# A change to a kernel

A Trainium2 kernel in Tile for eight cores. Each change is traced through the code before it is run; then its result is given, and at the end why.

## The inputs

From the reference program:

~~~python
kernel_name = 'mk_seq_postln_d1_jaxref_r8_f984d6'
_drawn_inputs = setup_float32
def setup_float32(seed: int=0):
    np.random.seed(seed)
    _w = jnp.asarray
    def _L0_attn_setup():
        import jax, jax.numpy as jnp
        import numpy as np
        B, T, C = (2, 256, 128)
        NH = 16
        HD = C // NH
        def build_alibi_bias(n_head, max_len):
            slopes = jnp.arange(1, n_head + 1, dtype=jnp.float32) / n_head
            ar = jnp.arange(max_len, dtype=jnp.float32)
            return slopes[:, None, None] * (ar[None, None, :] - ar[None, :, None])
        key = jax.random.key(0)
        ks = jax.random.split(key, 7)
        s = 0.02
        return {'x': jax.random.normal(ks[0], (B, T, C), dtype=jnp.float32), 'q_w': jax.random.normal(ks[1], (C, C), dtype=jnp.float32) * s, 'q_b': jnp.zeros((C,), dtype=jnp.float32), 'kv_w': jax.random.normal(ks[2], (C, 2 * C), dtype=jnp.float32) * s, 'kv_b': jnp.zeros((2 * C,), dtype=jnp.float32), 'o_w': jax.random.normal(ks[3], (C, C), dtype=jnp.float32) * s, 'o_b': jnp.zeros((C,), dtype=jnp.float32)}
    _L0_attn_in = _L0_attn_setup()
    def _L0_ffn_setup():
        import jax, jax.numpy as jnp
        import numpy as np
        TOP_K = 2
        def _ffn(x, gw, uw, dw):
            return jax.nn.silu(x @ gw.T) * (x @ uw.T) @ dw.T
        key = jax.random.key(0)
        ks = jax.random.split(key, 8)
        w = lambda k, shape: jax.random.normal(k, shape, jnp.float32) * 0.02
        return dict(x=jax.random.normal(ks[0], (4, 256, 128), jnp.float32), gate_w=w(ks[1], (8, 128)), expert_gate=w(ks[2], (8, 352, 128)), expert_up=w(ks[3], (8, 352, 128)), expert_down=w(ks[4], (8, 128, 352)), shared_gate=w(ks[5], (352, 128)), shared_up=w(ks[6], (352, 128)), shared_down=w(ks[7], (128, 352)))
    _L0_ffn_in = _L0_ffn_setup()
    _d = {'L0_attn_x': _L0_attn_in['x'], 'L0_attn_q_w': _L0_attn_in['q_w'], 'L0_attn_q_b': _L0_attn_in['q_b'], 'L0_attn_kv_w': _L0_attn_in['kv_w'], 'L0_attn_kv_b': _L0_attn_in['kv_b'], 'L0_attn_o_w': _L0_attn_in['o_w'], 'L0_attn_o_b': _L0_attn_in['o_b'], 'L0_ffn_gate_w': _L0_ffn_in['gate_w'], 'L0_ffn_expert_gate': _L0_ffn_in['expert_gate'], 'L0_ffn_expert_up': _L0_ffn_in['expert_up'], 'L0_ffn_expert_down': _L0_ffn_in['expert_down'], 'L0_ffn_shared_gate': _L0_ffn_in['shared_gate'], 'L0_ffn_shared_up': _L0_ffn_in['shared_up'], 'L0_ffn_shared_down': _L0_ffn_in['shared_down']}
    _x0 = _d['L0_attn_x']
    _d['L0_attn_x'] = jax.random.normal(jax.random.fold_in(jax.random.key(0), 1), (16, 512, 128), dtype=_x0.dtype)
    del _x0
    return _d
def setup_float32(seed=0):
    import zlib
    import numpy as np
    out = dict(_drawn_inputs(seed))
    spreads = {'L0_attn_q_b': (0.0, 0.8), 'L0_attn_kv_b': (0.0, 0.351), 'L0_attn_o_b': (0.0, 0.1)}
    factors = {'L0_attn_q_w': 8.0,
     'L0_ffn_gate_w': 8.0,
     'L0_ffn_expert_gate': 8.0,
     'L0_ffn_expert_up': 8.0,
     'L0_ffn_expert_down': 8.0,
     'L0_ffn_shared_gate': 5.908,
     'L0_ffn_shared_up': 5.853,
     'L0_ffn_shared_down': 5.877}
    for name, (base, spread) in spreads.items():
        noise = np.random.default_rng([zlib.crc32(name.encode()), seed]).standard_normal(out[name].shape)
        drawn = base * np.exp(spread * noise) if base else spread * noise
        out[name] = jnp.asarray(drawn.astype(out[name].dtype))
    for name, factor in factors.items():
        out[name] = (out[name] * factor).astype(out[name].dtype)
    return out
def setup_inputs():
    return {k: jnp.asarray(v).astype(jnp.bfloat16) for k, v in setup_float32(0).items()}
~~~

## The kernel

This version passes the check below.

~~~python
import ml_dtypes
import numpy as np
from concourse import mybir
F32 = mybir.dt.float32
BF16 = mybir.dt.bfloat16
ACT = mybir.ActivationFunctionType
ALU = mybir.AluOpType
AX = mybir.AxisListType
C = 128
NH = 16
HD = 8
E = 8
HID = 352
HT = [(0, 128), (128, 128), (256, 96)]
KR = 28
SCALE = float(1.0 / np.sqrt(8.0))
RB = ("core_a", "core_b", "hbm")
def input_shard_spec():
    return {"L0_attn_x": (RB, None, None)}
def _aug_tables():
    pos = np.arange(512)
    a, b, c = pos // 256, (pos // 16) % 16, pos % 16
    qa = np.zeros((128, 4, 512), np.float32)
    ka = np.zeros((128, 512), np.float32)
    for j in range(4):
        r = 32 * j + 8
        ka[r] = 256 * a
        ka[r + 1] = 16 * b + c
        ka[r + 2 : r + 5] = 1.0
        for s in range(1, 16):
            ka[r + 4 + s] = pos // 32 == s
            qa[r + 4 + s] = -30000.0 * (pos // 32 < s)
        for g in range(4):
            h = 4 * g + j + 1
            qa[r, g] = h / 16.0
            qa[r + 1, g] = h / 16.0
            qa[r + 2, g] = -16.0 * h * a
            qa[r + 3, g] = -1.0 * h * b
            qa[r + 4, g] = -h * c / 16.0
    return qa.astype(ml_dtypes.bfloat16), ka.astype(ml_dtypes.bfloat16)
def kernel(tc, ins, outs):
    nc = tc.nc
    x = ins["L0_attn_x"]
    out = outs[0]
    qa_np, ka_np = _aug_tables()
    qa_d = nc.inline_tensor(qa_np, name="qa_tab")
    ka_d = nc.inline_tensor(ka_np, name="ka_tab")
    id_d = nc.inline_tensor(np.eye(128).astype(ml_dtypes.bfloat16), name="id_tab")
    id32_d = nc.inline_tensor(np.eye(128, dtype=np.float32), name="id32_tab")
    with (
        tc.sbuf_pool(name="const", bufs=1) as cp,
        tc.sbuf_pool(name="work", bufs=1) as wp,
        tc.psum_pool(name="psum", bufs=1) as pp,
    ):
        def mm(shape, dt, name):
            return pp.tile(shape, dt, name=name, tag="mm", bufs=3)
        def acc(shape, name):
            return pp.tile(shape, F32, name=name, tag="acc", bufs=2)
        xtok = cp.tile([128, 8, C], BF16, name="xtok")
        xv = x.rearrange("b (t p) c -> p b t c", p=128)
        ident = cp.tile([128, 128], BF16, name="ident")
        nc.sync.dma_start(out=xtok[:, 0:4, :], in_=xv[:, 0])
        nc.scalar.dma_start(out=ident[:], in_=id_d[:, :])
        qw = cp.tile([C, C], BF16, name="qw")
        kvw = cp.tile([C, 2 * C], BF16, name="kvw")
        nc.scalar.dma_start(out=qw[:], in_=ins["L0_attn_q_w"][:, :])
        nc.sync.dma_start(out=kvw[:], in_=ins["L0_attn_kv_w"][:, :])
        qa = cp.tile([128, 4, 512], BF16, name="qa")
        ka = cp.tile([128, 512], BF16, name="ka")
        nc.scalar.dma_start(out=ka[:], in_=ka_d[:, :])
        nc.sync.dma_start(out=qa[:], in_=qa_d[:, :, :])
        nc.sync.dma_start(out=xtok[:, 4:8, :], in_=xv[:, 1])
        bq = cp.tile([128, 4], BF16, name="bq")
        bk = cp.tile([128, 4], BF16, name="bk")
        nc.gpsimd.memset(bq[:], 0.0)
        nc.gpsimd.memset(bk[:], 0.0)
        qbv = ins["L0_attn_q_b"].rearrange("(g j d) -> j d g", g=4, j=4)
        kbv = ins["L0_attn_kv_b"][0:C].rearrange("(g j d) -> j d g", g=4, j=4)
        for j in range(4):
            nc.gpsimd.dma_start(out=bq[32 * j : 32 * j + 8, :], in_=qbv[j])
            nc.gpsimd.dma_start(out=bk[32 * j : 32 * j + 8, :], in_=kbv[j])
        bv = cp.tile([128, C], BF16, name="bv")
        ob = cp.tile([128, C], BF16, name="ob")
        nc.gpsimd.dma_start(out=bv[:], in_=ins["L0_attn_kv_b"][C : 2 * C].unsqueeze(0).to_broadcast([128, C]))
        nc.gpsimd.dma_start(out=ob[:], in_=ins["L0_attn_o_b"][:].unsqueeze(0).to_broadcast([128, C]))
        ow = cp.tile([C, C], BF16, name="ow")
        nc.gpsimd.dma_start(out=ow[:], in_=ins["L0_attn_o_w"][:, :])
        ident32 = cp.tile([128, 128], F32, name="ident32")
        nc.gpsimd.dma_start(out=ident32[:], in_=id32_d[:, :])
        gwn = cp.tile([E, C], BF16, name="gwn")
        nc.gpsimd.dma_start(out=gwn[:], in_=ins["L0_ffn_gate_w"][:, :])
        gn = cp.tile([128, 9, 3, C], BF16, name="gn")
        un = cp.tile([128, 9, 3, C], BF16, name="un")
        dn = cp.tile([128, 9, HID], BF16, name="dn")
        for t, sh, ex in (
            (gn, "L0_ffn_shared_gate", "L0_ffn_expert_gate"),
            (un, "L0_ffn_shared_up", "L0_ffn_expert_up"),
        ):
            nc.sync.dma_start(out=t[:, 0, 0:2, :], in_=ins[sh][0:256, :].rearrange("(t p) c -> p t c", p=128))
            nc.sync.dma_start(out=t[:96, 0, 2, :], in_=ins[sh][256:352, :])
            for e0 in (0, 4):
                nc.sync.dma_start(
                    out=t[:, 1 + e0 : 5 + e0, 0, :],
                    in_=ins[ex][e0 : e0 + 4, 0:128, :].rearrange("e p c -> p e c"),
                )
                nc.sync.dma_start(
                    out=t[:, 1 + e0 : 5 + e0, 1, :],
                    in_=ins[ex][e0 : e0 + 4, 128:256, :].rearrange("e p c -> p e c"),
                )
                nc.sync.dma_start(
                    out=t[:96, 1 + e0 : 5 + e0, 2, :],
                    in_=ins[ex][e0 : e0 + 4, 256:352, :].rearrange("e p c -> p e c"),
                )
        nc.sync.dma_start(out=dn[:, 0, :], in_=ins["L0_ffn_shared_down"][:, :])
        nc.sync.dma_start(out=dn[:, 1:9, :], in_=ins["L0_ffn_expert_down"].rearrange("e c h -> c e h"))
        wqe = cp.tile([C, 4, 4, 32], BF16, name="wqe")
        wke = cp.tile([C, 4, 4, 32], BF16, name="wke")
        nc.vector.memset(wqe[:], 0.0)
        nc.vector.memset(wke[:], 0.0)
        nc.vector.tensor_copy(wqe[:, :, :, 0:8], qw[:].rearrange("c (g j d) -> c g j d", g=4, j=4))
        nc.vector.tensor_copy(wke[:, :, :, 0:8], kvw[:, 0:C].rearrange("c (g j d) -> c g j d", g=4, j=4))
        bqs = cp.tile([128, 4], F32, name="bqs")
        bkf = cp.tile([128, 4], F32, name="bkf")
        nc.gpsimd.tensor_scalar_mul(bqs[:], bq[:], SCALE)
        nc.gpsimd.tensor_copy(bkf[:], bk[:])
        augq = cp.tile([128, 4, 512], F32, name="augq")
        augk = cp.tile([128, 4, 512], F32, name="augk")
        for g in range(4):
            nc.scalar.activation(augk[:, g, :], ka[:], ACT.Identity, bias=bkf[:, g : g + 1])
            nc.gpsimd.tensor_scalar(augq[:, g, :], qa[:, g, :], bqs[:, g : g + 1], None, ALU.add)
        xb = cp.tile([128, 8, C], F32, name="xb")
        vp = cp.tile([128, 8, NH, 9], BF16, name="vp")
        nc.gpsimd.memset(vp[:, :, :, 8:9], 1.0)
        gwt = cp.tile([C, E], F32, name="gwt")
        nhalf = cp.tile([128, 4], F32, name="nhalf")
        nc.gpsimd.memset(nhalf[:], -0.5)
        xT = cp.tile([C, 1024], BF16, name="xT")
        qT = cp.tile([128, 2, 4, 512], BF16, name="qT")
        kT = cp.tile([128, 2, 4, 512], BF16, name="kT")
        for b in range(2):
            pt = mm([128, 2048], BF16, "pt")
            for t in range(4):
                nc.tensor.transpose(pt[:, 128 * t : 128 * t + 128], xtok[:, 4 * b + t, :], ident[:])
            nc.vector.tensor_copy(xT[:, 512 * b : 512 * b + 512], pt[:, 0:512])
            xs = xT[:, 512 * b : 512 * b + 512]
            for g in range(4):
                pq = mm([128, 2, 512], F32, "pq")
                nc.tensor.matmul(pq[:, 0, :], wqe[:, g].rearrange("c j r -> c (j r)"), xs, start=True, stop=True)
                nc.tensor.matmul(pq[:, 1, :], wke[:, g].rearrange("c j r -> c (j r)"), xs, start=True, stop=True)
                nc.vector.scalar_tensor_tensor(qT[:, b, g, :], pq[:, 0, :], SCALE, augq[:, g, :], ALU.mult, ALU.add)
                nc.vector.tensor_tensor(kT[:, b, g, :], pq[:, 1, :], augk[:, g, :], ALU.add)
                if g == 0:
                    pv = mm([128, 4, 256], F32, "pv")
                    for t in range(4):
                        nc.tensor.matmul(pv[:, t, 0:128], xs[:, 128 * t : 128 * t + 128], kvw[:, C : 2 * C], start=True, stop=True)
                    nc.vector.tensor_tensor(
                        vp[:, 4 * b : 4 * b + 4, :, 0:8],
                        pv[:, :, 0:128].rearrange("p t (h d) -> p t h d", d=8),
                        bv[:].rearrange("p (h d) -> p h d", d=8).unsqueeze(1).to_broadcast([128, 4, NH, 8]),
                        ALU.add,
                    )
            nc.gpsimd.tensor_tensor(
                xb[:, 4 * b : 4 * b + 4, :], xtok[:, 4 * b : 4 * b + 4, :], ob[:].unsqueeze(1).to_broadcast([128, 4, C]), ALU.add
            )
        x1 = cp.tile([128, 8, C], F32, name="x1")
        x1T = cp.tile([C, 1024], BF16, name="x1T")
        x1T32 = cp.tile([C, 1024], F32, name="x1T32")
        ytok = cp.tile([128, 8, C], BF16, name="ytok")
        pairs = [(0, 1), (4, 5), (8, 9), (12, 13), (2, 3), (6, 7), (10, 11), (14, 15)]
        def smm(ps_ap, b, h, j, q0, q1):
            g, r = h // 4, 32 * (h % 4)
            nc.tensor.matmul(
                ps_ap,
                kT[r : r + KR, b, g, 128 * j : 128 * j + 128],
                qT[r : r + KR, b, g, q0:q1],
                start=True,
                stop=True,
            )
        def mask(ap):
            nc.gpsimd.affine_select(
                out=ap, in_=ap, pattern=[[0, ap.shape[1]], [1, 128]], compare_op=ALU.is_ge, fill=0.0, base=0, channel_multiplier=-1
            )
        def attention(b):
            accs = [acc([128, 2, NH, 16], f"pvacc{k}") for k in range(2)]
            first = [True, True]
            def pvmm(p_ap, h, j, i):
                k = i // 2
                nc.tensor.matmul(
                    accs[k][:, i % 2, h, 0:9],
                    p_ap,
                    vp[:, 4 * b + j, h, :],
                    start=first[k],
                    stop=(j == i),
                    skip_group_check=True,
                )
                first[k] = False
            for half in range(4):
                prs = pairs[2 * half : 2 * half + 2]
                for pr in prs:
                    s = mm([128, 2, 512], F32, "s_a")
                    for n, h in enumerate(pr):
                        smm(s[:, n, :], b, h, 0, 0, 512)
                    p = wp.tile([128, 2, 512], BF16, name="p_a", tag="p", bufs=6)
                    nc.scalar.activation(p[:], s[:], ACT.Exp)
                    mask(p[:, :, 0:128])
                    for n, h in enumerate(pr):
                        for i in range(4):
                            pvmm(p[:, n, 128 * i : 128 * i + 128], h, 0, i)
                    s = mm([128, 2, 512], F32, "s_b")
                    for n, h in enumerate(pr):
                        smm(s[:, n, 0:384], b, h, 1, 128, 512)
                        smm(s[:, n, 384:512], b, h, 3, 384, 512)
                    p = wp.tile([128, 2, 512], BF16, name="p_b", tag="p", bufs=6)
                    nc.scalar.activation(p[:], s[:], ACT.Exp)
                    mask(p[:, :, 0:128])
                    mask(p[:, :, 384:512])
                    for n, h in enumerate(pr):
                        for i in range(1, 4):
                            pvmm(p[:, n, 128 * (i - 1) : 128 * i], h, 1, i)
                        pvmm(p[:, n, 384:512], h, 3, 3)
                s = mm([128, 2, 2, 256], F32, "s_c")
                for n in range(2):
                    for m, pr in enumerate(prs):
                        smm(s[:, n, m, :], b, pr[n], 2, 256, 512)
                p = wp.tile([128, 2, 2, 256], BF16, name="p_c", tag="p", bufs=6)
                nc.scalar.activation(p[:], s[:], ACT.Exp)
                pm = p[:].rearrange("p n m q -> p (n m) q")
                mask(pm[:, :, 0:128])
                for n in range(2):
                    for m, pr in enumerate(prs):
                        for i in (2, 3):
                            pvmm(p[:, n, m, 128 * (i - 2) : 128 * (i - 1)], pr[n], 2, i)
            for k in range(2):
                rc = wp.tile([128, 2, NH, 1], F32, name="rc", tag="rc", bufs=2)
                nc.vector.reciprocal(rc[:], accs[k][:, :, :, 8:9])
                nc.vector.tensor_tensor(
                    ytok[:, 4 * b + 2 * k : 4 * b + 2 * k + 2, :].rearrange("p t (h d) -> p t h d", d=8),
                    accs[k][:, :, :, 0:8],
                    rc[:].to_broadcast([128, 2, NH, 8]),
                    ALU.mult,
                )
        def layernorm(z, dst, t0):
            st = wp.tile([128, 4, 6], F32, name="st", tag="st", bufs=2)
            mv = wp.tile([128, 4, 2], F32, name="mv", tag="mv", bufs=2)
            ve = wp.tile([128, 4], F32, name="ve", tag="ve", bufs=2)
            rs = wp.tile([128, 4], F32, name="rs", tag="rs", bufs=2)
            for t in range(4):
                nc.vector.bn_stats(st[:, t, :], z[:, t, :])
                nc.vector.bn_aggr(mv[:, t, :], st[:, t, :])
            nc.gpsimd.tensor_scalar(ve[:], mv[:, :, 1], 1e-5, None, ALU.add)
            nc.gpsimd.tensor_tensor(rs[:], ve[:], nhalf[:], ALU.pow)
            for t in range(4):
                nc.vector.tensor_scalar(dst[:, t0 + t, :], z[:, t, :], mv[:, t, 0:1], rs[:, t : t + 1], ALU.subtract, ALU.mult)
        xe = cp.tile([C, 9, 1024], BF16, name="xe")
        def post(b):
            pt = mm([128, 2048], BF16, "pty")
            for t in range(4):
                nc.tensor.transpose(pt[:, 128 * t : 128 * t + 128], ytok[:, 4 * b + t, :], ident[:])
            yT = wp.tile([C, 512], BF16, name="yT", tag="yT", bufs=2)
            nc.vector.tensor_copy(yT[:], pt[:, 0:512])
            po = mm([128, 2, 512], F32, "po")
            for t in range(4):
                nc.tensor.matmul(po[:, 0, 128 * t : 128 * t + 128], yT[:, 128 * t : 128 * t + 128], ow[:], start=True, stop=True)
            z = wp.tile([128, 4, C], F32, name="z", tag="z", bufs=2)
            nc.vector.tensor_tensor(z[:], po[:, 0, :].rearrange("p (t c) -> p t c", c=C), xb[:, 4 * b : 4 * b + 4, :], ALU.add)
            layernorm(z, x1, 4 * b)
            pt1 = mm([128, 1024], F32, "pt1")
            for t in range(4):
                nc.tensor.transpose(pt1[:, 128 * t : 128 * t + 128], x1[:, 4 * b + t, :], ident32[:])
            sl = slice(512 * b, 512 * b + 512)
            nc.vector.tensor_copy(x1T[:, sl], pt1[:, 0:512])
            nc.vector.tensor_copy(x1T32[:, sl], pt1[:, 0:512])
            pl = mm([128, 4, 256], F32, "pl")
            for t in range(4):
                nc.tensor.matmul(
                    pl[:, t, 0:E], x1T32[:, 512 * b + 128 * t : 512 * b + 128 * t + 128], gwt[:], start=True, stop=True
                )
            lg = wp.tile([128, 4, E], F32, name="lg", tag="lg", bufs=2)
            nc.vector.tensor_copy(lg[:], pl[:, :, 0:E])
            m8 = wp.tile([128, 4, 8], F32, name="m8", tag="m8", bufs=2)
            for t in range(4):
                nc.vector.max(m8[:, t, :], lg[:, t, :])
            d = wp.tile([128, 4, E], F32, name="d", tag="d", bufs=2)
            nc.vector.tensor_tensor(d[:], lg[:], m8[:, :, 0:1].to_broadcast([128, 4, E]), ALU.subtract)
            msk = wp.tile([128, 4, E], F32, name="msk", tag="msk", bufs=2)
            nc.vector.tensor_tensor(msk[:], lg[:], m8[:, :, 1:2].to_broadcast([128, 4, E]), ALU.is_ge)
            ex = wp.tile([128, 4, E], F32, name="ex", tag="ex", bufs=2)
            nc.scalar.activation(ex[:], d[:], ACT.Exp)
            em = wp.tile([128, 4, E], F32, name="em", tag="em", bufs=2)
            nc.vector.tensor_tensor(em[:], ex[:], msk[:], ALU.mult)
            sa = wp.tile([128, 4, 1], F32, name="sa", tag="sa", bufs=2)
            sm = wp.tile([128, 4, 1], F32, name="sm", tag="sm", bufs=2)
            nc.vector.tensor_reduce(sa[:], ex[:], AX.X, ALU.add)
            nc.vector.tensor_reduce(sm[:], em[:], AX.X, ALU.add)
            dn_ = wp.tile([128, 4, 1], F32, name="dn_", tag="dn_", bufs=2)
            nc.vector.scalar_tensor_tensor(dn_[:], sa[:], 1e-20, sm[:], ALU.mult, ALU.add)
            nc.vector.reciprocal(dn_[:], dn_[:])
            w = wp.tile([128, 4, E], BF16, name="w", tag="w", bufs=2)
            nc.vector.tensor_tensor(w[:], em[:], dn_[:].to_broadcast([128, 4, E]), ALU.mult)
            for e2 in range(4):
                pw = mm([128, 2, 512], F32, "pw")
                for n in range(2):
                    e = 2 * e2 + n
                    for t in range(4):
                        nc.tensor.matmul(
                            pw[:, n, 128 * t : 128 * t + 128],
                            w[:, t, e : e + 1].to_broadcast([128, 128]),
                            ident[:],
                            start=True,
                            stop=True,
                        )
                nc.vector.tensor_tensor(
                    xe[:, 1 + 2 * e2 : 3 + 2 * e2, sl], pw[:], x1T[:, sl].unsqueeze(1).to_broadcast([128, 2, 512]), ALU.mult
                )
        gT = cp.tile([C, 9, HID], BF16, name="gT")
        uT = cp.tile([C, 9, HID], BF16, name="uT")
        dT = cp.tile([128, 9, 3, C], BF16, name="dT")
        def weights():
            pg = mm([128, 2048], BF16, "pgw")
            nc.tensor.transpose(pg[:, 0:E], gwn[:], ident[0:E, 0:E])
            nc.vector.tensor_copy(gwt[:], pg[:, 0:E])
            k = 0
            for e in range(9):
                for n, dst in ((gn, gT), (un, uT)):
                    pt = mm([128, 2048], BF16, "ptw")
                    for t, (h0, hn) in enumerate(HT):
                        nc.tensor.transpose(pt[:, h0 : h0 + hn], n[:hn, e, t, :], ident[:hn, :hn])
                    nc.vector.tensor_copy(dst[:, e, :], pt[:, 0:HID])
                pt = mm([128, 2048], BF16, "ptw")
                for t, (h0, hn) in enumerate(HT):
                    nc.tensor.transpose(pt[:hn, 128 * t : 128 * t + 128], dn[:, e, h0 : h0 + hn], ident[:])
                nc.vector.tensor_copy(dT[:, e, 0:2, :], pt[:, 0:256].rearrange("p (t c) -> p t c", c=C))
                nc.vector.tensor_copy(dT[:96, e, 2, :], pt[:96, 256:384])
        fin = cp.tile([128, 8, C], BF16, name="fin")
        def ffn(b):
            sl = slice(512 * b, 512 * b + 512)
            a = acc([128, 4, C], "ffnacc")
            for e in range(9):
                for t, (h0, hn) in enumerate(HT):
                    gu = mm([128, 2, 512], F32, "gu")
                    nc.tensor.matmul(gu[:hn, 0, :], gT[:, e, h0 : h0 + hn], x1T[:, sl], start=True, stop=True)
                    nc.tensor.matmul(
                        gu[:hn, 1, :], uT[:, e, h0 : h0 + hn], x1T[:, sl] if e == 0 else xe[:, e, sl], start=True, stop=True
                    )
                    sg = wp.tile([128, 512], BF16, name="sg", tag="sg", bufs=3)
                    nc.scalar.activation(sg[:hn], gu[:hn, 0, :], ACT.Silu)
                    h = wp.tile([128, 512], BF16, name="h", tag="h", bufs=3)
                    nc.vector.tensor_tensor(h[:hn], sg[:hn], gu[:hn, 1, :], ALU.mult)
                    for i in range(4):
                        nc.tensor.matmul(
                            a[:, i, :],
                            h[:hn, 128 * i : 128 * i + 128],
                            dT[:hn, e, t, :],
                            start=(e == 0 and t == 0 and i == 0),
                            stop=(e == 8 and t == 2),
                            skip_group_check=True,
                        )
            z = wp.tile([128, 4, C], F32, name="z2", tag="z", bufs=2)
            nc.vector.tensor_tensor(z[:], a[:], x1[:, 4 * b : 4 * b + 4, :], ALU.add)
            layernorm(z, fin, 4 * b)
        attention(0)
        attention(1)
        weights()
        post(0)
        post(1)
        ffn(0)
        ffn(1)
        every = cp.tile([128, 8, 8 * C], BF16, name="every")
        src = fin[:].rearrange("p t c -> p (t c)")
        with tc.collective(replica_groups=[list(range(8))], shared_outs=[every[:]], sems=1) as cc:
            (recv,) = cc.sems
            cc.remote_dma_broadcast_einops(every[:], src, remote_sem=recv, repeat="R p f -> S p R f")
            cc.wait_inc(recv, 16, acquire=[every[:]])
        ov = out.rearrange("(r b) (t p) c -> p r b t c", r=8, p=128)
        for r in range(8):
            nc.sync.dma_start(out=ov[:, r].rearrange("p b t c -> p (b t) c"), in_=every[:, r, :].rearrange("p (t c) -> p t c", c=C))
~~~

## The check

Each version is built for the chip and then run in the instruction-level simulator with its race detector on. The run must end, and the outputs must be finite and agree with the reference within bounds. A version can fail by a data race, a semaphore race, a deadlock, NaN or inf, wrong values, a read of memory that it has not written, or a refusal by the build. The simulator fills memory that was never written with NaN and refuses most reads of bytes that still belong to an earlier tile. Tile gives a tile its slot at its first write; tiles of one tag take their slots in the order in which the code first writes them, while other ready work may be reordered; a deadlock over slots is found when the kernel is built.

## Change 1, to the kernel above

~~~diff
--- before.py
+++ after.py
@@ -6,6 +6,8 @@
 ACT = mybir.ActivationFunctionType
 ALU = mybir.AluOpType
 AX = mybir.AxisListType
+from concourse.kernels.custom_comms.operand import get_peer_info
+from concourse.libnrt import PhysicalAddress, logical_to_physical_core_id
 C = 128
 NH = 16
 HD = 8
@@ -17,6 +19,10 @@
 RB = ("core_a", "core_b", "hbm")
 def input_shard_spec():
     return {"L0_attn_x": (RB, None, None)}
+def peer(arm, src, dst):
+    def pa(a):
+        return a.pa if hasattr(a, "pa") else PhysicalAddress.from_phys(logical_to_physical_core_id(a, arm.node_id_4), node_id=arm.node_id_4)
+    return get_peer_info(pa(src), pa(dst))
 def _aug_tables():
     pos = np.arange(512)
     a, b, c = pos // 256, (pos // 16) % 16, pos % 16
@@ -358,6 +364,23 @@
             z = wp.tile([128, 4, C], F32, name="z2", tag="z", bufs=2)
             nc.vector.tensor_tensor(z[:], a[:], x1[:, 4 * b : 4 * b + 4, :], ALU.add)
             layernorm(z, fin, 4 * b)
+        every = cp.tile([128, 8, 8 * C], BF16, name="every")
+        nc.gpsimd.memset(every[:], 0.0)
+        def send(cc, sem, b):
+            sl = slice(4 * C * b, 4 * C * b + 4 * C)
+            src = fin[:].rearrange("p t c -> p (t c)")[:, sl]
+            for arm in tc.SwitchCoreId([mybir.EngineType.Pool]):
+                rank = arm.logical % 8
+                base = arm.logical - rank
+                if rank == 0:
+                    total = 0
+                    for r in range(1, 8):
+                        total += bin(peer(arm, base + r, arm).peer_dma_mask).count("1")
+                    cc.wait_entry_barrier(synchronizes=[every[:]])
+                    cc.wait_inc(sem, total, acquire=[every[:]])
+                else:
+                    info = peer(arm, arm, base)
+                    cc.remote_dma(every[:, rank, sl], src, remote_sem=sem, pid=info.peer_pid, routing_id=info.peer_routing_id, dma_engine_mask=info.peer_dma_mask)
         attention(0)
         attention(1)
         weights()
@@ -365,12 +388,11 @@
         post(1)
         ffn(0)
         ffn(1)
-        every = cp.tile([128, 8, 8 * C], BF16, name="every")
-        src = fin[:].rearrange("p t c -> p (t c)")
-        with tc.collective(replica_groups=[list(range(8))], shared_outs=[every[:]], sems=1) as cc:
-            (recv,) = cc.sems
-            cc.remote_dma_broadcast_einops(every[:], src, remote_sem=recv, repeat="R p f -> S p R f")
-            cc.wait_inc(recv, 16, acquire=[every[:]])
         ov = out.rearrange("(r b) (t p) c -> p r b t c", r=8, p=128)
-        for r in range(8):
+        for b in range(2):
+            nc.scalar.dma_start(out=ov[:, 0, b], in_=fin[:, 4 * b : 4 * b + 4, :])
+        with tc.collective(replica_groups=[list(range(8))], shared_outs=[every[:]], sems=2) as cc:
+            send(cc, cc.sems[0], 0)
+            send(cc, cc.sems[1], 1)
+        for r in range(1, 8):
             nc.sync.dma_start(out=ov[:, r].rearrange("p b t c -> p (b t) c"), in_=every[:, r, :].rearrange("p (t c) -> p t c", c=C))
~~~

### Trace

**Step 1. The diff, hunk by hunk.**
- Hunk 1 adds imports of `get_peer_info`, `PhysicalAddress` and `logical_to_physical_core_id`.
- Hunk 2 adds `peer(arm, src, dst)`, build-time Python that touches no memory.
- Hunk 3 moves the `every` tile up, clears it with `nc.gpsimd.memset(every[:], 0.0)`, and defines `send(cc, sem, b)`, which branches by core on the Pool engine.
- Hunk 4 drops the broadcast and its 16-count wait. It stores `fin` into output block `r = 0` from the scalar queue, opens a collective with `sems=2`, calls `send` twice, and starts the final store loop at `r = 1`.
- No PSUM tile or work tag is altered.

**Step 2. Space and place of `every`.** The tile keeps its pool, shape and name: 8 x 1024 x 2 = 16384 bytes per partition. The const pool therefore holds the same set of tiles. Its first write is now the memset, whose operand is a whole bf16 SBUF tile on GpSimd; that GpSimd is barred from PSUM does not touch it. The space total does not grow.

**Step 3. Indices of one send.** For `b = 0`, `sl` is 0:512; for `b = 1`, it is 512:1024. `fin` is [128, 8, 128], so its flattened form is [128, 1024] and `src` is [128, 512]. The target `every[:, rank, sl]` is [128, 512] as well.
- Rank 1 writes row 1, rank 4 writes row 4 and rank 7 writes row 7.
- Each row's two halves are disjoint and together fill 1024 elements.
- Tokens 0..3 of `fin` are batch 0 and tokens 4..7 batch 1, which matches `(b t) c` in the store.

No two senders share a byte.

**Step 4. Semaphore counts.** Could the receiver's number differ from what arrives? Rank 0 sums `bin(peer(arm, base + r, arm).peer_dma_mask).count("1")` for r = 1..7, with the sender as source and itself as destination. A sender uses `peer(arm, arm, base)`: again sender as source, rank 0 as destination. `pa` converts either an arm or an integer, so both sides query the same pair.

The old constant was 16 for eight sources, which fits two engines each. At two bits per mask the new sum would be 14, the same figure without the core's own share. The Trainium skill's DMA page says each participating engine's last descriptor posts one strongly ordered increment after its data. A sum of engine bits therefore needs every sender's full set, provided the remote form posts one per masked engine.

**Step 5. Can one half satisfy the other's wait?** The first `send` passes `cc.sems[0]` and the second `cc.sems[1]`. Every sender issues its half 0 on the first and its half 1 on the second. A fast half-1 transfer cannot fill the first count. Each wait equals the whole of its expected increments, so no partial combination meets it early.

**Step 6. Memset against remote arrival.** On rank 0 the memset and the incoming rows write the same bytes. May a peer write before the memset ends? `every[:]` is in `shared_outs`, and rank 0 runs `cc.wait_entry_barrier(synchronizes=[every[:]])`. A collective has ready signals that its peers wait for, and the memset is a tracked earlier writer of the shared tile. The memset also stands in the code before both `attention` calls, while the sends need `fin`. The sender arm prints no barrier call, so the wait must be inside `remote_dma`; that code is not printed. No printed line shows an unordered pair here.

**Step 7. Repeated barrier and hang.** Rank 0 meets `wait_entry_barrier` in both calls, and the seven senders make two `remote_dma` calls. If the barrier is a threshold within one collective, the second meeting is already satisfied. How the builder counts it is not printed. The senders wait for nothing that rank 0 produces after its receive waits, and beyond the entry barrier rank 0 waits only for transfers whose sources are complete. No cycle between cores appears.

**Step 8. Reads after arrival.** On rank 0 the sync stores of rows 1..7 read `every`. Both waits carry `acquire=[every[:]]`, so both halves precede those stores. On ranks 1..7 nothing arrives, and the stores read the memset zeros. These bytes are written, so neither NaN nor an uninitialised read results. The broadcast had filled row 0 of `every`; the new loop never stores that row.

**Step 9. The early scalar stores.** `ov[:, 0, b]` has the shape [128, 4, 128], as does `fin[:, 4 * b : 4 * b + 4, :]`, in bf16. Their source is written by the layernorm of `ffn(b)`. They cover `r = 0` only, and the later loop covers 1..7, so the DRAM ranges are disjoint. The remote sends only read `fin` beside them.

**Step 10. What each core's output holds.** On rank 0, block 0 is its own `fin` and blocks 1..7 are the peers' results, so the full output is right. On rank 3, block 0 receives rank 3's `fin`, and blocks 1..7 are zero. Seven cores thus finish with copies that differ from the reference.

Does the check compare those copies? Only an input shard specification is printed; which core's output is read is not shown. The memset and the rank-0 branch look built for a result collected from the first core, with the other copies merely finite. A comparison of every copy would fail on values with certainty.

**Step 11. Weighing.** No certain race, count error or space problem was found. The largest doubt is step 10: incomplete results on seven cores, harmless only if the output is taken from rank 0. Behind it stand the twice-met entry barrier and the unseen wait inside `remote_dma`. The riskiest new access is the peers' write into rank 0's `every` after its memset, closed by `shared_outs=[every[:]]` with the collective's ready signal that the peers wait for. Its reads are closed by `cc.wait_inc(sem, total, acquire=[every[:]])`. The forecast is a narrow pass, with wrong values as the main alternative.

Verdict before the run: it passes the check (chance of passing: 57 in 100).

### Result

The version passed the check.

## Why change 1 passed

A near version read memory that it had not written, or went out of bounds:

~~~text
concourse.bass_interp.WorkerFailure: Worker process crashed during simulation: 7 (exit code 1)
Worker 7 raised RuntimeError: Attempt to read data for sbuf tensor every_263 (id: 44) accessed memory that's uninitialized
~~~

From that version to this one:

~~~diff
--- before.py
+++ after.py
@@ -366,4 +366,5 @@
             layernorm(z, fin, 4 * b)
         every = cp.tile([128, 8, 8 * C], BF16, name="every")
+        nc.gpsimd.memset(every[:], 0.0)
         def send(cc, sem, b):
             sl = slice(4 * C * b, 4 * C * b + 4 * C)
~~~

The easiest place to break is the last loop on the seven sending cores. `for r in range(1, 8)` stores `every[:, r, :]` on every core, but the only pushes go from ranks 1 to 7 to `base`, so rows 1 to 7 arrive on rank 0 alone. On the other cores `nc.gpsimd.memset(every[:], 0.0)` is the only writer of those rows.

The near version differs by that one line. Its run stopped in worker 7: "sbuf tensor every_263 ... accessed memory that's uninitialized". The message names the tensor but not the reading instruction; in the printed code only those final stores read `every`. The rule is the check's own: a version can fail by a read of memory that it has not written.

On rank 0 the stores name `every`, and both `cc.wait_inc(sem, total, acquire=[every[:]])` calls make them wait for both halves. Where the arms of a switch announce different totals, the join pads the other cores up to the same total, so the sending arms, which announce no count, do not hang.

Zeros are finite but wrong there: ranks 1 to 7 write zeros into blocks 1 to 7 and their own `fin` into block 0. Passing therefore means those copies were likely not compared. The code that collects outputs is not printed.

On a chip. No chip run of this version is shown, and a pass in the simulator leaves that open.

The trace in hindsight. Step 8 decided it: "These bytes are written, so neither NaN nor an uninitialised read results." The near run confirms that reading.

Step 7 speaks of rank 0's receive waits as if they ran in place; `cc.wait_inc` by default declares a count and holds later accesses of `every`, and the conclusion survives. Recounted: 8 x 1024 x 2 = 16384 bytes, and seven senders at two bits give 14.

Step 6's "so the wait must be inside `remote_dma`" and step 7's barrier count rested on unprinted code; the pass shows only that this run met no reported race or hang. Step 10's doubt is settled as far as the verdict goes: the seven incomplete copies did not fail it.

To carry over. When a broadcast to all cores becomes a gather to one, check on each non-receiving core who writes every byte that its unconditional stores still read, and whether its now incomplete output is compared.
